# A change to a kernel

A Trainium2 kernel in raw Bass for eight cores. Each change is traced through the code before it is run; then its result is given, and at the end why.

## The inputs

From the reference program:

~~~python
kernel_name = 'mk_rec_standalone_d1_rec_r8_442ca6'
~~~

The reference program's inputs, by name, type and shape, before any split over the cores:

~~~text
r_input_ids: int32 [2048, 64]
L0_rec_item_emb: float32 [25001, 64]
L0_rec_pos_emb: float32 [64, 64]
L0_rec_ln1_g: float32 [2, 64]
L0_rec_ln1_b: float32 [2, 64]
L0_rec_Wq: float32 [2, 64, 64]
L0_rec_bq: float32 [2, 64]
L0_rec_Wk: float32 [2, 64, 64]
L0_rec_bk: float32 [2, 64]
L0_rec_Wv: float32 [2, 64, 64]
L0_rec_bv: float32 [2, 64]
L0_rec_ln2_g: float32 [2, 64]
L0_rec_ln2_b: float32 [2, 64]
L0_rec_W1: float32 [2, 64, 64]
L0_rec_b1: float32 [2, 64]
L0_rec_W2: float32 [2, 64, 64]
L0_rec_b2: float32 [2, 64]
L0_rec_lnf_g: float32 [64]
L0_rec_lnf_b: float32 [64]
L0_rec_out_item_emb: float32 [25000, 64]
~~~

## The kernel

This version passes the check below. Parts that the changes do not touch are left out, as marked.

~~~python
from contextlib import ExitStack
import concourse.bass as bass
from concourse import mybir
F32 = mybir.dt.float32
BF16 = mybir.dt.bfloat16
I32 = mybir.dt.int32
ALU = mybir.AluOpType
ACT = mybir.ActivationFunctionType
AX = mybir.AxisListType.X
P = 128
CORES = 8
LANES = 4
WIDE = 2
TILES = 8
PAIRS = TILES // 2
# ... lines 16 to 24 left out
    def at(self, n, *name):
        return n * self.per_pass + self.index[name]
# ... lines 27 to 33 left out
def recommender(nc, ids, item_emb, pos_emb, wqT, wkT, wv, w1, w2, cols, rows, out_emb, const, out):
    B, S = ids.shape
    NI, D = item_emb.shape
    NO = out_emb.shape[0]
    MASK_ID = NI - 1
    assert S == 64 and D == 64 and B % P == 0
    BATCH = 16 * LANES
    PASSES = B // BATCH
    T = B * S // P
    GROUPS = B // P
    TQ = T // P if T >= P else 1
# ... lines 45 to 54 stand in the diff
    RAWS = 4
    EL = 4
    PIECE = 4 * EL
# ... lines 58 to 64 stand in the diff
            return ctx.enter_context(nc.semaphore(name))
        hid = ctx.enter_context(nc.sbuf_tensor("s_hid", [P, B], F32))
        embT = ctx.enter_context(nc.sbuf_tensor("s_embT", [P, HALF], F32))
        outs_all = ctx.enter_context(nc.sbuf_tensor("s_outs", [P, SBUFS * 2 * NSL], F32))
        outs = [outs_all[:, b * 2 * NSL:(b + 1) * 2 * NSL] for b in range(SBUFS)]
        raw = [outs_all[:, b * 1024:(b + 1) * 1024].rearrange("p (a f) -> p a f", f=D) for b in range(RAWS)]
        ph1 = ctx.enter_context(ExitStack())
        def sb(name, shape, dt=F32):
            return ph1.enter_context(nc.sbuf_tensor("s_" + name, shape, dt))
        ident = sb("ident", [P, P])
# ... lines 75 to 82 left out
        bd = {k: sb("bd_" + k, [P, P]) for k in ("m", "w1", "w2", "w1b", "w2b")}
# ... lines 84 to 89 left out
        col = sb("col", [P, cols.shape[1]])
# ... lines 91 to 99 left out
        last_all = sb("last_all", [P, PASSES])
        LN = range(LANES)
        GR = range(LANES // WIDE)
        work = sb("work", [P, 14, 512])
        def slot(i):
            return work[:, i, :]
        def tiles(i):
            return work[:, i, :].rearrange("p (t f) -> p t f", f=D)
        tokens = sb("tokens", [P, SEQS, TILES, D])
# ... lines 109 to 115 left out
        VG = sb("VG", [P, LANES, PAIRS, P])
# ... lines 117 to 120 left out
        def S2N(u, n):
            spare = u < WIDE and n % 2
            return (S2Nb[:, u, :] if spare else S2[:, LANES + u, :]).rearrange("p (t f) -> p t f", f=D)
        cstage = S2[:, 0:5, :].rearrange("p a f -> p (a f)")
        idf, idn = S2[:, 5, 0:P], S2[:, 5, P:2 * P]
        ids_in = S2[:, 5, 2 * P:3 * P].bitcast(I32)
        wq_d = S2[0:D, 6, 0:256].rearrange("p (l f) -> p l f", l=2)
        wk_s = S2[0:D, 6, 256:512].rearrange("p (l f) -> p l f", l=2)
# ... lines 129 to 141 stand in the diff
        st = {k: sb("st_" + k, [P, LANES, TILES]) for k in
              ("max", "den", "rden", "rq", "qs", "qsr", "qtok", "qrow")}
        kflag = [sb(f"kflag{g}", [P, LANES, 32]) for g in GR]
# ... lines 145 to 163 left out
        X2 = ph1.enter_context(nc.sbuf_tensor("s_X2", [P, PASSES, D], F32))
        pl = [ph1.enter_context(nc.psum_tensor(f"pl{u}", [P, 512], F32)) for u in LN]
        pr = ph1.enter_context(nc.psum_tensor("pr", [P, 512], F32))
        pm = ph1.enter_context(nc.psum_tensor("pm", [P, 512], F32))
        po = [ph1.enter_context(nc.psum_tensor(f"po{i}", [P, 512], F32)) for i in range(2)]
        AT_Q, AT_XL, AT_T, AT_G = P, P + WIDE * TILES, 2 * P, 3 * P
# ... lines 170 to 194 left out
        pe_g = [sem(f"pe_g{g}") for g in GR]
        dve_row = sem("dve_row")
# ... lines 197 to 208 left out
        PL = [Steps(pe_g[g], pe_steps) for g in GR]
        DR = Steps(dve_row, [("now",), ("kept",), ("xlm",), ("abn",)] + norm_steps("_a")
# ... lines 211 to 217 left out
        dve_end = sem("dve_end")
        act_end = sem("act_end")
        pe_end = sem("pe_end")
        DE = Steps(dve_end, end_steps)
        AE = Steps(act_end, [("yT",), ("hT",), ("fin",)])
        PE = Steps(pe_end, [("yT",), ("h",), ("o",), ("z",), ("fin",)])
        product = sem("product")
        banks = [po[0], po[1], pl[0], pl[1], pl[2], pl[3]]
# ... lines 226 to 237 stand in the diff
        def bc(ap, w=D):
            return ap.unsqueeze(2).broadcast_to([ap.shape[0], ap.shape[1], w])
        zeros = [bd["m"], bd["w1"], bd["w2"], bdv, bdg, bd["w1b"], bd["w2b"], last_i, G2B, bv3, BLK[0], BLK[1], P2T,
                 kflag[0], kflag[1], LT, X2]
        CLEARED = len(zeros) + 1
        CLEARED_ALL = CLEARED + 2 * LANES
# ... lines 244 to 280 left out
        def load_raw(act, load):
            n, items = emb_parts(load)
# ... lines 283 to 286 left out
        def table_pe(pe, rounds):
            for r in rounds:
                load, e = ROUNDS[r]
                n, items = emb_parts(load)
# ... lines 291 to 298 left out
        def table_act(act, rounds):
            for r in rounds:
                load, e = ROUNDS[r]
                n, items = emb_parts(load)
# ... lines 303 to 415 left out
        def all_set(engine):
            engine.wait_ge(loaded, 16 * LOADS)
            engine.wait_ge(cleared, CLEARED_ALL)
            engine.wait_ge(set_act, SET_ACT)
            engine.wait_ge(const_set, len(CW) - 1)
            engine.wait_ge(set_dve, SET_DVE)
            engine.wait_ge(idflag_made, 1)
        def sequence_made(engine, n, u):
            engine.wait_ge(seq_made, (n * LANES + u + 1) * (TILES // PER))
        def flat(tile, lo=0, hi=512):
            return tile.rearrange("p t f -> p (t f)")[:, lo:hi] if len(tile.shape) == 3 else tile[:, lo:hi]
        def turn(bank, tile, pairs=PAIRS):
            for x in range(pairs):
                m = nc.tensor.transpose(bank[:, x * P:(x + 1) * P], flat(tile, x * P, (x + 1) * P), ident[:])
            return m
# ... lines 431 to 530 stand in the diff
            if first is not None:
                g, n = first
                lanes = [(v, g * WIDE + v) for v in range(WIDE)]
            if second is not None:
                g2, n2 = second
                lanes2 = [(v, g2 * WIDE + v) for v in range(WIDE)]
            if second is not None:
                for v, u in lanes2:
                    pe.wait_ge(dve_g[g2], DL[g2].at(n2, "prob", v))
                    turn(pl[u], XN[u]).then_inc(pe_g[g2], 1)
            if first is not None:
                for v, u in lanes:
# ... lines 543 to 545 left out
                    turn(pl[u], SEQ(n, u)).then_inc(pe_g[g], 1)
            if rows is not None:
                for gg in GR:
                    pe.wait_ge(dve_g[gg], DL[gg].at(rows, "last", 1))
                if first is not None:
                    pe.wait_ge(dve_g[1 - g], DL[1 - g].at(n, "qs"))
                for u in LN:
# ... lines 553 to 560 stand in the diff
                        m = nc.tensor.matmul(pr[32 * u:32 * u + 32, 0:P], P2T[:, x, 32 * u:32 * u + 32],
                                             S2N(u, done)[:, 2 * x:2 * x + 2, :].rearrange("p t f -> p (t f)"),
# ... lines 563 to 569 stand in the diff
                    for t in range(TILES):
                        ab, x = t % 2, t // 2
# ... lines 572 to 577 stand in the diff
                    pe.wait_ge(dve_g[g], DL[g].at(n, "hat1", v))
                    turn(pl[u], XN[u]).then_inc(pe_g[g], 1)
                pe.wait_ge(dve_z[g], DZ[g].at(n, "kflag"))
                if rows is not None:
                    pe.wait_ge(dve_row, DR.at(rows, "xlm"))
                elif g == 1:
                    pe.wait_ge(dve_g[0], DL[0].at(n, "qs"))
                elif n > 0:
                    pe.wait_ge(dve_g[1], DL[1].at(n - 1, "qs"))
                if done is not None:
                    pe.wait_ge(dve_row, DR.at(done, "g2"))
                nc.tensor.transpose(pm[:, 0:P], kflag[g][:].rearrange("p u t -> p (u t)"), ident[:]).then_inc(pe_g[g], 1)
# ... lines 590 to 607 stand in the diff
                    nc.tensor.matmul(pl[u][:], bd["m"][:], QT[u][:], start=True, stop=True).then_inc(pe_g[g], 1)
# ... lines 609 to 615 stand in the diff
                for x in range(PAIRS):
                    m = nc.tensor.matmul(pl[u][:, x * P:(x + 1) * P], KT[u][:, x * P:(x + 1) * P], bdv[:],
                                         start=False, stop=(x == PAIRS - 1), skip_group_check=True)
                m.then_inc(pe_g[g], 1)
# ... lines 620 to 627 left out
            def scores(v, u):
# ... lines 629 to 633 left out
                for k in range(TILES):
                    for ab in range(2):
                        h = slice(64 * ab, 64 * ab + 64)
                        m = nc.tensor.matmul(pl[u][h, k * S:(k + 1) * S], G[v][h, k * S:(k + 1) * S], KT[u][h, k * S:(k + 1) * S],
                                             start=False, stop=(k == TILES - 1), skip_group_check=True)
                m.then_inc(pe_g[g], 1)
            if first is not None:
                values(*lanes[0])
                values(*lanes[1])
# ... lines 643 to 660 stand in the diff
                m.then_inc(pe_row, 1)
            if second is not None:
# ... lines 663 to 670 stand in the diff
            if second is not None:
# ... lines 672 to 680 stand in the diff
                    nc.tensor.matmul(pl[u][:], bd["w2"][:], KT[u][:], start=True, stop=True).then_inc(pe_g[g2], 1)
            if second is not None:
                for v, u in lanes2:
                    pe.wait_ge(dve_g[g2], DL[g2].at(n2, "seq2", v))
# ... lines 685 to 697 stand in the diff
            if second is not None:
                g2, n2 = second
                lanes2 = [(v, g2 * WIDE + v) for v in range(WIDE)]
                for v, u in lanes2:
                    act.wait_ge(pe_g[g2], PL[g2].at(n2, "pT", v))
                    for s in range(2):
                        h = slice(64 * s, 64 * s + 64)
                        nc.scalar.activation(BLK[v][h, :, h], pl[u][h, :].rearrange("p (k i) -> p k i", i=S),
                                             ACT.Copy).then_inc(act_g[g2], 1)
            if first is not None:
                g, n = first
                lanes = [(v, g * WIDE + v) for v in range(WIDE)]
                for v, u in lanes:
# ... lines 711 to 721 stand in the diff
                    nc.scalar.activation(QT[u][:], pl[u][:], ACT.Identity, scale=col[:, 0:1], bias=col[:, 1:2]).then_inc(act_g[g], 1)
# ... lines 723 to 751 stand in the diff
            if first is not None:
# ... lines 753 to 776 stand in the diff
            elif name == "diff":
                m = nc.vector.tensor_tensor(b["diff"], e(1), e(4), ALU.subtract)
            elif name == "m2":
                m = nc.vector.tensor_tensor(b["m2"], e(2), e(5), ALU.add)
            elif name == "spread":
                dve.wait_ge(sem, at("diff"))
                m = nc.vector.scalar_tensor_tensor(out=b["diff"], in0=b["diff"], scalar=16.0, in1=b["diff"], op0=ALU.mult, op1=ALU.mult)
            elif name == "var64":
                dve.wait_ge(sem, at("spread"))
                m = nc.vector.scalar_tensor_tensor(out=b["m2"], in0=b["m2"], scalar=64 * EPS, in1=b["diff"], op0=ALU.add, op1=ALU.add)
            elif name == "seed":
                dve.wait_ge(sem, at("var64"))
                m = nc.vector.tensor_scalar(b["rho"].bitcast(I32), b["m2"].bitcast(I32), -0.5, SEED, ALU.mult, ALU.add)
            elif name == "half":
                dve.wait_ge(sem, at("seed"))
                m = nc.vector.scalar_tensor_tensor(out=b["tmp"], in0=b["rho"], scalar=-1.0 / 18, in1=b["rho"], op0=ALU.mult, op1=ALU.mult)
            elif name == "times":
                dve.wait_ge(sem, at("half"))
                m = nc.vector.tensor_tensor(b["tmp"], b["tmp"], b["m2"], ALU.mult)
            elif name == "newton":
                dve.wait_ge(sem, at("times"))
                m = nc.vector.scalar_tensor_tensor(out=b["rho"], in0=b["tmp"], scalar=1.5, in1=b["rho"], op0=ALU.add, op1=ALU.mult)
            elif name == "e1":
                dve.wait_ge(sem, at("newton"))
                m = nc.vector.scalar_tensor_tensor(out=b["tmp"], in0=b["rho"], scalar=1.0 / 9, in1=b["m2"], op0=ALU.mult, op1=ALU.mult)
            elif name == "e2":
                dve.wait_ge(sem, at("e1"))
                m = nc.vector.tensor_tensor(b["tmp"], b["tmp"], b["rho"], ALU.mult)
            elif name == "poly":
                dve.wait_ge(sem, at("e2"))
                m = nc.vector.scalar_tensor_tensor(out=b["tmp"], in0=b["tmp"], scalar=-10.0 / 3, in1=b["tmp"], op0=ALU.add, op1=ALU.mult)
            else:
                dve.wait_ge(sem, at("poly"))
                m = nc.vector.scalar_tensor_tensor(out=b["rstd"], in0=b["tmp"], scalar=5.0, in1=b["rho"], op0=ALU.add, op1=ALU.mult)
            m.then_inc(sem, 1)
        def half_dve(dve, first=None, second=None, zero=None, rows=None, done=None, end=None, slices={}, table=((), ())):
# ... lines 813 to 818 left out
                    nc.vector.scalar_tensor_tensor(out=XN[u][:], in0=bc(sz["sum"][:, u, 1, :]), scalar=-0.5, in1=SEQ(n, u),
                                                   op0=ALU.mult, op1=ALU.add).then_inc(dve_g[g], 1)
                for v, u in lanes:
                    dve.wait_ge(dve_g[g], DL[g].at(n, "cen1", v))
                    nc.vector.tensor_tensor(XN[u][:], XN[u][:], bc(sz["rstd"][:, u, 1, :]), ALU.mult).then_inc(dve_g[g], 1)
# ... lines 824 to 852 left out
                nc.vector.scalar_tensor_tensor(out=XN[u][:], in0=bc(sz["sum"][:, u, 0, :]), scalar=-0.5,
                                               in1=pl[u][:].rearrange("p (t f) -> p t f", f=D),
                                               op0=ALU.mult, op1=ALU.add).then_inc(dve_g[g2], 1)
            def scale(v, u):
                dve.wait_ge(dve_g[g2], DL[g2].at(n2, "cen2", v))
                nc.vector.tensor_tensor(XN[u][:], XN[u][:], bc(sz["rstd"][:, u, 0, :]), ALU.mult).then_inc(dve_g[g2], 1)
# ... lines 859 to 882 left out
            def softmax_weights(v, u):
# ... lines 884 to 890 left out
                nc.vector.tensor_tensor(XN[u][:], XN[u][:], bc(st["rq"][:, u, :]), ALU.mult).then_inc(dve_g[g], 1)
            def next_layer(v, u):
                dve.wait_ge(pe_g[g2], PL[g2].at(n2, "o", v))
                nc.vector.scalar_tensor_tensor(out=S2T[u], in0=pl[u][:], scalar=col[:, 8:9], in1=QT[u],
                                               op0=ALU.add, op1=ALU.add).then_inc(dve_g[g2], 1)
            def last_tokens():
                dve.wait_ge(dve_g[g2], DL[g2].at(n2, "seq2", WIDE - 1))
                if n2 > 0:
                    dve.wait_ge(pe_row, PR.at(n2 - 1, "xl"))
                for ab in range(2):
                    h = slice(64 * ab, 64 * ab + 64)
# ... lines 902 to 908 stand in the diff
                token_stats(*lanes0[1])
            if done is not None:
                dve.wait_ge(pe_row, PR.at(done, "a2"))
                dve.wait_ge(dve_row, DR.at(done, "rb"))
                nc.vector.tensor_scalar(A2[:], pr[:, 0:D], rs["ra"][:, 0:1], None, ALU.mult).then_inc(dve_row, 1)
                dve.wait_ge(dve_row, DR.at(done, "a2a"))
                nc.vector.scalar_tensor_tensor(out=A2[:], in0=pr[:, D:P], scalar=rs["rb"][:, 0:1], in1=A2[:],
                                               op0=ALU.mult, op1=ALU.add).then_inc(dve_row, 1)
            if rows is not None:
                nc.vector.tensor_copy(last_now[:], last_all[:, bass.ds(rows, 1)]).then_inc(dve_row, 1)
                nc.vector.tensor_copy(kept_now[:], kept_all[:, bass.ds(rows * (LANES * TILES), LANES * TILES)]).then_inc(dve_row, 1)
                dve.wait_ge(pe_row, PR.at(rows, "xl"))
                dve.wait_ge(dve_row, DR.at(rows, "now"))
                nc.vector.tensor_scalar(XLM[:], pm[:, AT_XL:AT_XL + D], last_now[:, 0:1], None, ALU.mult).then_inc(dve_row, 1)
                dve.wait_ge(dve_row, DR.at(rows, "xlm"))
                nc.vector.bn_stats(rbn[:], XLM[:]).then_inc(dve_row, 1)
                dve.wait_ge(dve_row, DR.at(rows, "abn"))
# ... lines 926 to 942 stand in the diff
            if done is not None:
                dve.wait_ge(pe_row, PR.at(done, "o2"))
                nc.vector.tensor_tensor(X2a[:], pr[:, P:P + D], row[:, 2, :], ALU.add).then_inc(dve_row, 1)
                dve.wait_ge(dve_row, DR.at(done, "x2a"))
                nc.vector.scalar_tensor_tensor(out=X2[:, bass.ds(done, 1), :].rearrange("p n f -> p (n f)"), in0=X2a[:],
                                               scalar=rs["qm"][:, 0:1], in1=Q2[:], op0=ALU.mult, op1=ALU.add).then_inc(dve_row, 1)
            if rows is not None:
                nc.vector.tensor_scalar(rs["mean"][:], rs["sum"][:], 0.5, None, ALU.mult).then_inc(dve_row, 1)
            if second is not None:
                dve.wait_ge(dve_g[g2], DL[g2].at(n2, "bn2", WIDE - 1))
# ... lines 953 to 981 left out
            if zero is not None:
                nc.vector.tensor_scalar(kflag[g0][:, 0:WIDE, 0:TILES], sz["sum"][:, of_group, 1, :], 0.0, None, ALU.is_equal).then_inc(dve_z[g0], 1)
# ... lines 984 to 986 left out
            if rows is not None:
                dve.wait_ge(pe_row, PR.at(rows, "g2"))
                nc.vector.scalar_tensor_tensor(out=G2B[:, :, 0:16], in0=pm[:, AT_G:AT_G + P].rearrange("p (u r) -> p u r", r=32)[:, :, 0:16],
                                               scalar=cbias[:, 1:2], in1=abrow[:].rearrange("p (u r) -> p u r", r=32)[:, :, 0:16],
                                               op0=ALU.add, op1=ALU.mult).then_inc(dve_row, 1)
# ... lines 992 to 1000 stand in the diff
                                               op0=ALU.is_equal, op1=ALU.max).then_inc(dve_row, 1)
            if first is not None:
                shifted_scores(*lanes[0])
            if rows is not None:
                dve.wait_ge(pe_row, PR.at(rows, "flag"))
                nc.vector.tensor_reduce(rs["max"][:], pr[:], AX, ALU.max).then_inc(dve_row, 1)
                dve.wait_ge(dve_row, DR.at(rows, "max"))
                nc.vector.tensor_scalar(rs["negmax"][:], rs["max"][:], -1.0, None, ALU.mult).then_inc(dve_row, 1)
# ... lines 1009 to 1019 left out
            if rows is not None:
                dve.wait_ge(act_row, AR.at(rows, "exp"))
                nc.vector.reciprocal(rs["rden"][:], rs["den"][:]).then_inc(dve_row, 1)
                dve.wait_ge(dve_row, DR.at(rows, "rden"))
                nc.vector.tensor_tensor(rs["ra"][:], rs["rden"][:], ab01[:, 0:1], ALU.mult).then_inc(dve_row, 1)
                nc.vector.tensor_tensor(rs["rb"][:], rs["rden"][:], ab01[:, 1:2], ALU.mult).then_inc(dve_row, 1)
                dve.wait_ge(pe_row, PR.at(rows, "p2T"))
                kn = kept_now[:].rearrange("p (u t) -> p u t", u=LANES).unsqueeze(2).broadcast_to([P, LANES, 2, TILES])
                for x in range(PAIRS):
# ... lines 1029 to 1046 stand in the diff
            half(engine, first=(1, 0), second=(0, 0), zero=(0, 1), table=share(2))
            half(engine, first=(0, 1), second=(1, 0), zero=(1, 1), table=share(3))
# ... lines 1049 to 1070 stand in the diff
            def _(pool):
                setup_pool(pool)
                table_rows = pool.to_reg(NI)
# ... lines 1074 to 1083 left out
                def place(j):
# ... lines 1085 to 1089 left out
                    nc.gpsimd.tensor_tensor(here, here, bc(kept_all[:, j * PER:(j + 1) * PER]), ALU.mult).then_inc(seq_made, 1)
# ... lines 1091 to 1097 left out
            def _(act):
                setup_act(act)
                all_set(act)
# ... lines 1101 to 1107 stand in the diff
                all_set(pe)
                all_halves(half_pe, pe)
                multiply(pe, TAIL)
            @block.vector
            def _(dve):
# ... lines 1113 to 1119 stand in the diff
    half, i = p // 64, p % 64
    ident = np.eye(P)
    key = np.arange(512)
# ... lines 1123 to 1127 left out
    used = (p % 32) < 16
# ... lines 1129 to 1144 left out
    rows = np.stack([x["ln1_g"][0], x["ln1_b"][0], x["bv"][0], x["ln1_g"][1], x["ln1_b"][1], x["bv"][1]])
# ... lines 1146 to 1161 left out
~~~

## The check

Each version is built for the chip and then run in the instruction-level simulator with its race detector on. The run must end, and the outputs must be finite and agree with the reference within bounds. A version can fail by a data race, a semaphore race, a deadlock, NaN or inf, wrong values, a read of memory that it has not written, or a refusal by the build. The simulator fills memory that was never written with NaN and refuses most reads of bytes that still belong to an earlier tile.

## Change 1, to the kernel above

~~~diff
--- before.py
+++ after.py
@@ -45,10 +45,10 @@
     TR = min(T, P)
     HALF = NO // 2
     NSL = 500
-    SLICES = NO // NSL
-    STORES = GROUPS * SLICES // 2
+    WINDOW = 4 * NSL
+    ITEMS = -(-NO // WINDOW)
+    STORES = PASSES * ITEMS
     SBUFS = 7
-    PG = P // BATCH
     SEQS = LANES * PASSES
     PER = 2
     LAG = 4
@@ -58,7 +58,7 @@
     CHUNK = P * PIECE
     RAW_LOADS = -(-NO // CHUNK)
     ROUNDS = [(k, e) for k in range(RAW_LOADS) for e in range(2) if e == 0 or (k + 1) * CHUNK <= NO]
-    assert HALF % NSL == 0 and (NO % CHUNK) % (2 * EL) == 0 and (NO % CHUNK) // (2 * EL) <= P
+    assert NO % WINDOW in (0, WINDOW // 2) and (NO % CHUNK) % (2 * EL) == 0 and (NO % CHUNK) // (2 * EL) <= P
     ctx = ExitStack()
     with ctx:
         def sem(name):
@@ -129,13 +129,13 @@
         bvt = S2[:, 7, 0:256].rearrange("p (k f) -> p k f", f=D)
         row0 = S2[:, 7, 256:256 + 3 * D].rearrange("p (k f) -> p k f", f=D)
         bvb = S2[:, 5, 3 * P:3 * P + 3 * D // 2].bitcast(BF16).rearrange("p (k f) -> p k f", f=D)
-        ends = VG[:, 0:2].rearrange("p u x f -> p (u x f)")
-        GP = PG * D
-        cenE = ends[:, 0:GP].rearrange("p (t f) -> p t f", f=D)
-        yTE, hTE, zE = (ends[:, i * GP:(i + 1) * GP] for i in (1, 2, 3))
-        zmE = ends[:, 4 * GP:5 * GP].rearrange("p (t f) -> p t f", f=D)
-        hatE = slot(7)[:, 0:2 * GP].rearrange("p (t f) -> p t f", f=2 * D)
-        finE = slot(7)[:, 2 * GP:4 * GP]
+        ends = tokens[:, 0:3].rearrange("p n t f -> p (n t f)")
+        cenE, zmE = ends[:, 0:D], ends[:, D:2 * D]
+        hatE = ends[:, P:2 * P]
+        finE = ends[:, 2 * P:3 * P]
+        yTE, hTE, zE = (ends[0:D, i * P:(i + 1) * P] for i in (3, 4, 5))
+        ebn = sb("ebn", [P, 6])
+        es = {k: sb("es_" + k, [P, 1]) for k in ("sum", "diff", "m2", "rho", "tmp", "rstd")}
         bn = sb("bn", [P, LANES, 2, TILES, 6])
         sz = {k: sb("sz_" + k, [P, LANES, 2, TILES]) for k in
               ("sum", "diff", "m2", "rho", "tmp", "rstd")}
@@ -226,12 +226,15 @@
         left = [sem(f"left{b}") for b in range(len(banks))]
         stored = [sem(f"stored{b}") for b in range(SBUFS)]
         LAST = PASSES - 1
-        EARLY = 2 * 19
+        TURN_TWO, TURN_THREE = ITEMS + 6, 2 * ITEMS
         home, used = [], [0] * len(banks)
-        for item in range(GROUPS * SLICES):
-            b = item % 4 if item < EARLY else (item - EARLY + 2) % len(banks)
-            used[b] += 1
-            home.append((b, used[b]))
+        for item in range(STORES):
+            pair = 0 if item < TURN_TWO else item % 2 if item < TURN_THREE else item % 3
+            used[2 * pair] += 1
+            used[2 * pair + 1] += 1
+            home.append((2 * pair, used[2 * pair]))
+        first_two = next(i for i in range(STORES) if home[i][0] == 2)
+        first_three = next(i for i in range(STORES) if home[i][0] == 4)
         ids_tiles = ids.rearrange("b s -> (b s)").rearrange("(q r p) -> r q p", r=TR, p=P)
         ids_rows = ids.rearrange("b s -> (b s)").rearrange("(c x a p) -> c a x p", x=PAIRS, a=2, p=P)
         ids_last = ids.rearrange("(n u t s) j -> u s t n j", u=LANES, t=TILES, s=2)
@@ -431,100 +434,98 @@
         def end_pe(pe, c, step):
             if step == "yT":
                 pe.wait_ge(dve_end, DE.at(c, "hatb"))
-                m = nc.tensor.transpose(pm[:, 0:GP], cenE.rearrange("p t f -> p (t f)"), ident[:])
+                m = nc.tensor.transpose(pr[0:D, 0:P], cenE, ident[:])
             elif step == "h":
                 pe.wait_ge(act_end, AE.at(c, "yT"))
-                m = nc.tensor.matmul(pm[:, 0:GP], bd["w1b"][:], yTE, start=True, stop=True)
+                m = nc.tensor.matmul(pr[0:D, 0:P], bd["w1b"][0:D, 0:D], yTE, start=True, stop=True)
             elif step == "o":
                 pe.wait_ge(act_end, AE.at(c, "hT"))
-                m = nc.tensor.matmul(pm[:, 0:GP], bd["w2b"][:], hTE, start=True, stop=True)
+                m = nc.tensor.matmul(pr[0:D, 0:P], bd["w2b"][0:D, 0:D], hTE, start=True, stop=True)
             elif step == "z":
                 pe.wait_ge(dve_end, DE.at(c, "z"))
-                m = nc.tensor.transpose(pm[:, 0:GP], zE, ident[:])
+                m = nc.tensor.transpose(pr[:, 0:D], zE, ident[0:D, 0:D])
             else:
                 pe.wait_ge(dve_end, DE.at(c, "hatc"))
-                for i in range(PG):
-                    m = nc.tensor.transpose(pm[:, i * P:(i + 1) * P], hatE[:, i, :], ident[:])
+                m = nc.tensor.transpose(pr[:, 0:P], hatE, ident[:])
             m.then_inc(pe_end, 1)
         def end_act(act, c, step):
             act.wait_ge(pe_end, PE.at(c, {"hT": "h"}.get(step, step)))
             if step == "yT":
-                m = nc.scalar.activation(yTE, pm[:, 0:GP], ACT.Identity, scale=col[:, 9:10], bias=col[:, 10:11])
+                m = nc.scalar.activation(yTE, pr[0:D, 0:P], ACT.Identity, scale=col[0:D, 9:10], bias=col[0:D, 10:11])
             elif step == "hT":
-                m = nc.scalar.activation(hTE, pm[:, 0:GP], ACT.Relu, bias=col[:, 7:8])
+                m = nc.scalar.activation(hTE, pr[0:D, 0:P], ACT.Relu, bias=col[0:D, 7:8])
             else:
-                m = nc.scalar.activation(finE, pm[:, 0:PG * P], ACT.Identity, scale=col[:, 12:13], bias=col[:, 13:14])
+                m = nc.scalar.activation(finE, pr[:, 0:P], ACT.Identity, scale=col[:, 12:13], bias=col[:, 13:14])
             m.then_inc(act_end, 1)
         def end_norm(dve, c, k, rows_in):
-            for t in range(PG):
-                m = nc.vector.bn_stats(bn[:, 0, 0, t, :], rows_in[:, t, :])
-            m.then_inc(dve_end, 1)
+            nc.vector.bn_stats(ebn[:], rows_in).then_inc(dve_end, 1)
             dve.wait_ge(dve_end, DE.at(c, "bn" + k))
             for name in CHAIN:
-                norm_step(dve, name, {q: sz[q][:, 0, 0, 0:PG] for q in sz}, lambda i: bn[:, 0, 0, 0:PG, i],
+                norm_step(dve, name, {q: es[q][:] for q in es}, lambda i: ebn[:, i:i + 1],
                           dve_end, lambda step: DE.at(c, step + "_" + k))
-            nc.vector.scalar_tensor_tensor(out=cenE, in0=bc(sz["sum"][:, 0, 0, 0:PG]), scalar=-0.5, in1=rows_in,
-                                           op0=ALU.mult, op1=ALU.add).then_inc(dve_end, 1)
+            dve.wait_ge(dve_end, DE.at(c, "rstd_" + k))
+            nc.vector.tensor_scalar(es["sum"][:], es["sum"][:], 0.5, None, ALU.mult).then_inc(dve_end, 1)
             dve.wait_ge(dve_end, DE.at(c, "cen" + k))
-            rstd = bc(sz["rstd"][:, 0, 0, 0:PG])
             if k == "b":
-                nc.vector.tensor_tensor(cenE, cenE, rstd, ALU.mult).then_inc(dve_end, 1)
+                nc.vector.tensor_scalar(cenE, rows_in, es["sum"][:, 0:1], es["rstd"][:, 0:1], ALU.subtract, ALU.mult).then_inc(dve_end, 1)
             else:
-                nc.vector.tensor_tensor(hatE.rearrange("p t (k f) -> p t k f", f=D),
-                                        cenE.unsqueeze(2).broadcast_to([P, PG, 2, D]),
-                                        rstd.unsqueeze(2).broadcast_to([P, PG, 2, D]), ALU.mult).then_inc(dve_end, 1)
+                nc.vector.tensor_scalar(hatE.rearrange("p (k f) -> p k f", f=D), rows_in.unsqueeze(1).broadcast_to([P, 2, D]),
+                                        es["sum"][:, 0:1], es["rstd"][:, 0:1], ALU.subtract, ALU.mult).then_inc(dve_end, 1)
         def end_dve(dve, c, step):
             if step == "b":
-                if c == 0:
-                    dve.wait_ge(pe_g[0], PL[0].at(LAST, "s2N", WIDE - 1))
-                dve.wait_ge(dve_row, DR.at(PG * c + PG - 1, "x2"))
-                end_norm(dve, c, "b", X2[:, PG * c:PG * c + PG, :])
+                dve.wait_ge(dve_row, DR.at(c, "x2"))
+                end_norm(dve, c, "b", X2[:, c, :])
             elif step == "z":
                 dve.wait_ge(pe_end, PE.at(c, "o"))
-                nc.vector.scalar_tensor_tensor(out=zE, in0=pm[:, 0:GP], scalar=col[:, 11:12], in1=yTE,
+                nc.vector.scalar_tensor_tensor(out=zE, in0=pr[0:D, 0:P], scalar=col[0:D, 11:12], in1=yTE,
                                                op0=ALU.add, op1=ALU.add).then_inc(dve_end, 1)
             elif step == "c":
                 dve.wait_ge(pe_end, PE.at(c, "z"))
-                nc.vector.tensor_tensor(zmE, pm[:, 0:GP].rearrange("p (t f) -> p t f", f=D),
-                                        bc(last_all[:, PG * c:PG * c + PG]), ALU.mult).then_inc(dve_end, 1)
+                nc.vector.tensor_scalar(zmE, pr[:, 0:D], last_all[:, c:c + 1], None, ALU.mult).then_inc(dve_end, 1)
                 dve.wait_ge(dve_end, DE.at(c, "zm"))
                 end_norm(dve, c, "c", zmE)
             else:
                 dve.wait_ge(act_end, AE.at(c, "fin"))
-                for i in range(PG):
-                    n = c * PG + i
-                    m = nc.vector.tensor_copy(hid[:, n * BATCH:(n + 1) * BATCH].rearrange("p (u t s) -> p u s t", u=LANES, s=2),
-                                              finE[:, i * P:(i + 1) * P].rearrange("p (u s t) -> p u s t", u=LANES, t=TILES)[:, :, 0:2, :])
-                m.then_inc(dve_end, 1)
-        def multiply(pe, group):
-            for k in group:
-                c, j, half = k // SLICES, k % SLICES // 2, k % 2
+                nc.vector.tensor_copy(hid[:, c * BATCH:(c + 1) * BATCH].rearrange("p (u t s) -> p u s t", u=LANES, s=2),
+                                      finE.rearrange("p (u s t) -> p u s t", u=LANES, t=TILES)[:, :, 0:2, :]).then_inc(dve_end, 1)
+        def window(k):
+            c, at = k // ITEMS, k % ITEMS * WINDOW
+            return c, at, min(WINDOW, NO - at) // 4
+        def multiply(pe, items):
+            for k in items:
+                c, at, w = window(k)
                 b, use = home[k]
-                if k % SLICES == 0:
+                if k % ITEMS == 0:
                     pe.wait_ge(dve_end, DE.at(c, "hid"))
                     pe.wait_ge(emb_put, len(ROUNDS))
-                if k == 0:
+                if k == first_two:
                     pe.wait_ge(act_g[0], AL[0].at(LAST, "s2N", WIDE - 1))
-                if k == EARLY:
+                if k == first_three:
                     pe.wait_ge(act_g[1], AL[1].at(LAST, "s2N", WIDE - 1))
                 if use > 1:
                     pe.wait_ge(left[b], use - 1)
-                at = slice(half * D, half * D + D)
-                nc.tensor.matmul(banks[b][:, 0:NSL], hid[at, c * P:(c + 1) * P], embT[at, j * NSL:(j + 1) * NSL],
-                                 start=True, stop=True).then_inc(product, 1)
-        def leave(engine, group):
-            for k in group:
+                    pe.wait_ge(left[b + 1], use - 1)
+                for half in range(2):
+                    for odd in range(2):
+                        h = slice(odd * D, odd * D + D)
+                        m = nc.tensor.matmul(banks[b + odd][half * BATCH:half * BATCH + BATCH, 0:w], hid[h, c * BATCH:(c + 1) * BATCH],
+                                             embT[h, at // 2 + half * w:at // 2 + half * w + w], start=True, stop=True, skip_group_check=True)
+                        if half == 1:
+                            m.then_inc(product, 1)
+        def leave(engine, items, odds=range(2)):
+            for k in items:
+                c, at, w = window(k)
                 b, use = home[k]
-                q = k // 2
-                if q >= SBUFS:
-                    engine.wait_ge(stored[q % SBUFS], 16 * (q // SBUFS))
-                engine.wait_ge(product, k + 1)
-                to = outs[q % SBUFS].rearrange("p (n h) -> p n h", h=2)[:, :, k % 2]
-                if engine is nc.scalar:
-                    m = nc.scalar.activation(to, banks[b][:, 0:NSL], ACT.Copy)
-                else:
-                    m = nc.vector.tensor_copy(to, banks[b][:, 0:NSL])
-                m.then_inc(left[b], 1)
+                if k >= SBUFS:
+                    engine.wait_ge(stored[k % SBUFS], 16 * (k // SBUFS))
+                for odd in odds:
+                    engine.wait_ge(product, 2 * k + odd + 1)
+                    to = outs[k % SBUFS][:, 0:2 * w].rearrange("p (n h) -> p n h", h=2)[:, :, odd]
+                    if engine is nc.scalar:
+                        m = nc.scalar.activation(to, banks[b + odd][:, 0:w], ACT.Copy)
+                    else:
+                        m = nc.vector.tensor_copy(to, banks[b + odd][:, 0:w])
+                    m.then_inc(left[b + odd], 1)
         def half_pe(pe, first=None, second=None, zero=None, rows=None, done=None, end=None, slices={}, table=((), ())):
             def point(name):
                 return slices.get(name, ())
@@ -553,8 +554,8 @@
                     m = nc.tensor.matmul(pm[32 * u:32 * u + 32, AT_XL:AT_XL + D], LT[:, u, :], dupI[:], start=True, stop=True)
                 m.then_inc(pe_row, 1)
             table_pe(pe, table[0])
-            if done is not None:
-                multiply(pe, point("a2"))
+            multiply(pe, point("a"))
+            if done is not None:
                 pe.wait_ge(dve_row, DR.at(done, "p2T", PAIRS - 1))
                 for u in LN:
                     for x in range(PAIRS):
@@ -563,7 +564,7 @@
                                              start=(x == 0), stop=(x == PAIRS - 1), skip_group_check=True)
                 m.then_inc(pe_row, 1)
             if end is not None:
-                end_pe(pe, end, "yT")
+                end_pe(pe, end, "fin")
             if second is not None:
                 for v, u in lanes2:
                     pe.wait_ge(act_g[g2], AL[g2].at(n2, "pB", v))
@@ -572,6 +573,7 @@
                         m = nc.tensor.matmul(pl[u][64 * ab:64 * ab + 64, x * P:(x + 1) * P], VG[:, u, x, D * ab:D * ab + D], BLK[v][:, t, :],
                                              start=True, stop=True, skip_group_check=True)
                     m.then_inc(pe_g[g2], 1)
+            multiply(pe, point("b"))
             if first is not None:
                 for v, u in lanes:
                     pe.wait_ge(act_g[g], AL[g].at(n, "keyT", v))
@@ -590,18 +592,11 @@
             if done is not None:
                 pe.wait_ge(dve_row, DR.at(done, "a2"))
                 nc.tensor.transpose(pr[0:D, 0:P], A2[:], ident[:]).then_inc(pe_row, 1)
-            if end is not None:
-                multiply(pe, point("h"))
-                end_pe(pe, end, "h")
+            multiply(pe, point("c"))
             if second is not None:
                 for v, u in lanes2:
                     pe.wait_ge(dve_g[g2], DL[g2].at(n2, "res1", v))
                     turn(pl[u], RES[u]).then_inc(pe_g[g2], 1)
-            if end is not None:
-                multiply(pe, point("o"))
-                end_pe(pe, end, "o")
-                multiply(pe, point("z"))
-                end_pe(pe, end, "z")
             if first is not None:
                 for v, u in lanes:
                     pe.wait_ge(act_g[g], AL[g].at(n, "qT", v))
@@ -609,7 +604,7 @@
             if done is not None:
                 pe.wait_ge(act_row, AR.at(done, "a2T"))
                 nc.tensor.matmul(pr[:, P:P + D], rT[:], wv2[:], start=True, stop=True).then_inc(pe_row, 1)
-                multiply(pe, point("o2"))
+            multiply(pe, point("d"))
             def values(v, u):
                 pe.wait_ge(act_g[g], AL[g].at(n, "g", v))
                 nc.tensor.matmul(pl[u][:], ones_b[:], bv3[:], start=True, stop=False, skip_group_check=True)
@@ -643,18 +638,20 @@
                 query_sums()
                 scores(*lanes[0])
             table_pe(pe, table[1])
+            multiply(pe, point("e"))
             if rows is not None:
                 pe.wait_ge(dve_row, DR.at(rows, "q"))
                 if first is not None:
                     pe.wait_ge(dve_g[g], DL[g].at(n, "qs"))
-                multiply(pe, point("q"))
                 nc.tensor.transpose(pm[0:D, AT_T:AT_T + P], Q2[:], ident[:]).then_inc(pe_row, 1)
             if first is not None:
                 scores(*lanes[1])
+            multiply(pe, point("f"))
             if rows is not None:
                 pe.wait_ge(act_row, AR.at(rows, "qT"))
                 nc.tensor.matmul(pm[:, AT_G:AT_G + P], m2dup[:], rT[:], start=True, stop=True).then_inc(pe_row, 1)
-                multiply(pe, point("s2"))
+                if end is not None:
+                    pe.wait_ge(act_end, AE.at(end, "fin"))
                 pe.wait_ge(dve_row, DR.at(rows, "g2"))
                 for u in LN:
                     m = nc.tensor.matmul(pr[32 * u:32 * u + 32, :], G2B[:, u, :], S2T[u][:], start=True, stop=False, skip_group_check=True)
@@ -663,8 +660,10 @@
                 for v, u in lanes2:
                     pe.wait_ge(dve_g[g2], DL[g2].at(n2, "hat2", v))
                     turn(pl[u], XN[u]).then_inc(pe_g[g2], 1)
-            if rows is not None:
-                multiply(pe, point("flag"))
+            if done is not None:
+                end_pe(pe, done, "yT")
+            multiply(pe, point("g"))
+            if rows is not None:
                 pe.wait_ge(dve_row, DR.at(rows, "flag2"))
                 nc.tensor.matmul(pr[:], rsel[:], flag2[:], start=False, stop=False, skip_group_check=True)
                 nc.tensor.matmul(pr[:], maskid[:], other[:], start=False, stop=True, skip_group_check=True).then_inc(pe_row, 1)
@@ -672,9 +671,9 @@
                 for v, u in lanes2:
                     pe.wait_ge(act_g[g2], AL[g2].at(n2, "yT", v))
                     nc.tensor.matmul(pl[u][:], bd["w1"][:], QT[u][:], start=True, stop=True).then_inc(pe_g[g2], 1)
-            if end is not None:
-                multiply(pe, point("fin"))
-                end_pe(pe, end, "fin")
+            if done is not None:
+                end_pe(pe, done, "h")
+            multiply(pe, point("h"))
             if second is not None:
                 for v, u in lanes2:
                     pe.wait_ge(act_g[g2], AL[g2].at(n2, "hT", v))
@@ -685,13 +684,16 @@
                     for x in range(PAIRS):
                         m = nc.tensor.transpose(pl[u][:, x * P:(x + 1) * P], S2T[u][:, x * P:(x + 1) * P], ident[:])
                     m.then_inc(pe_g[g2], 1)
-            if rows is not None:
-                multiply(pe, point("p2T"))
+            if done is not None:
+                end_pe(pe, done, "o")
+                end_pe(pe, done, "z")
+            multiply(pe, point("i"))
+            if rows is not None:
                 pe.wait_ge(act_row, AR.at(rows, "exp"))
                 for x in range(PAIRS):
                     m = nc.tensor.transpose(pr[:, x * P:(x + 1) * P], P2[:, x * P:(x + 1) * P], ident[:])
                 m.then_inc(pe_row, 1)
-            multiply(pe, point("rest"))
+            multiply(pe, point("j"))
         def half_act(act, first=None, second=None, zero=None, rows=None, done=None, end=None, slices={}, table=((), ())):
             def point(name):
                 return slices.get(name, ())
@@ -711,11 +713,10 @@
                     act.wait_ge(pe_g[g], PL[g].at(n, "keyT", v))
                     nc.scalar.activation(KT[u][:], pl[u][:], ACT.Copy).then_inc(act_g[g], 1)
             table_act(act, table[0])
+            leave(nc.scalar, point("a"))
             if end is not None:
-                for step, at in (("yT", "h"), ("hT", "o")):
-                    end_act(act, end, step)
-                    leave(nc.scalar, point(at))
-                leave(nc.scalar, point("z"))
+                end_act(act, end, "fin")
+            leave(nc.scalar, point("b"))
             if first is not None:
                 for v, u in lanes:
                     act.wait_ge(pe_g[g], PL[g].at(n, "hatT", v))
@@ -723,29 +724,31 @@
                 act.wait_ge(pe_g[g], PL[g].at(n, "kflagT"))
                 nc.scalar.activation(kflagT[g][:], pm[:, 0:P], ACT.Copy).then_inc(act_g[g], 1)
             if done is not None:
-                leave(nc.scalar, point("a2"))
                 act.wait_ge(pe_row, PR.at(done, "a2T"))
                 nc.scalar.activation(rT[:], pr[0:D, 0:P], ACT.Copy).then_inc(act_row, 1)
-                leave(nc.scalar, point("o2"))
+            leave(nc.scalar, point("c"))
             if first is not None:
                 for v, u in lanes:
                     act.wait_ge(pe_g[g], PL[g].at(n, "g", v))
                     nc.scalar.activation(G[v][:], pl[u][:], ACT.Identity, bias=cbias[:, 0:1]).then_inc(act_g[g], 1)
+            leave(nc.scalar, point("d"))
             if first is not None:
                 for v, u in lanes:
                     act.wait_ge(pe_g[g], PL[g].at(n, "v", v))
                     nc.scalar.activation(VG[:, u].rearrange("p x f -> p (x f)"), pl[u][:], ACT.Copy).then_inc(act_g[g], 1)
             table_act(act, table[1])
-            if rows is not None:
-                leave(nc.scalar, point("q"))
+            leave(nc.scalar, point("e"))
+            if rows is not None:
                 act.wait_ge(pe_row, PR.at(rows, "qT"))
                 nc.scalar.activation(rT[:], pm[0:D, AT_T:AT_T + P], ACT.Copy).then_inc(act_row, 1)
-                leave(nc.scalar, point("s2"))
-                leave(nc.scalar, point("flag"))
+            leave(nc.scalar, point("f"))
             if second is not None:
                 for v, u in lanes2:
                     act.wait_ge(pe_g[g2], PL[g2].at(n2, "yT", v))
                     nc.scalar.activation(QT[u][:], pl[u][:], ACT.Identity, scale=col[:, 2:3], bias=col[:, 3:4]).then_inc(act_g[g2], 1)
+            if done is not None:
+                end_act(act, done, "yT")
+            leave(nc.scalar, point("g"))
             def weights_exp(v, u):
                 act.wait_ge(dve_g[g], DL[g].at(n, "shift", v))
                 nc.scalar.activation(XN[u][:], XN[u][:], ACT.Exp).then_inc(act_g[g], 1)
@@ -753,24 +756,24 @@
                 weights_exp(*lanes[0])
                 if rows is None:
                     weights_exp(*lanes[1])
-            if end is not None:
-                leave(nc.scalar, point("fin"))
-                end_act(act, end, "fin")
+            leave(nc.scalar, point("h"))
             if second is not None:
                 for v, u in lanes2:
                     act.wait_ge(pe_g[g2], PL[g2].at(n2, "h", v))
                     nc.scalar.activation(KT[u][:], pl[u][:], ACT.Relu, bias=col[:, 4:5]).then_inc(act_g[g2], 1)
             if first is not None and rows is not None:
                 weights_exp(*lanes[1])
-            if rows is not None:
-                leave(nc.scalar, point("p2T"))
+            if done is not None:
+                end_act(act, done, "hT")
+            leave(nc.scalar, point("i"))
+            if rows is not None:
                 act.wait_ge(dve_row, DR.at(rows, "negmax"))
                 nc.scalar.activation(P2[:], pr[:], ACT.Exp, bias=rs["negmax"][:, 0:1], accum_out=rs["den"][:, 0:1]).then_inc(act_row, 1)
             if second is not None:
                 for v, u in lanes2:
                     act.wait_ge(pe_g[g2], PL[g2].at(n2, "s2N", v))
                     nc.scalar.activation(flat(S2N(u, n2)), pl[u][:], ACT.Copy).then_inc(act_g[g2], 1)
-            leave(nc.scalar, point("rest"))
+            leave(nc.scalar, point("j"))
         def norm_step(dve, name, b, e, sem, at):
             if name == "sum":
                 m = nc.vector.tensor_tensor(b["sum"], e(1), e(4), ALU.add)
@@ -902,7 +905,7 @@
                     nc.vector.tensor_copy(LT[h, mine2, 0:16].rearrange("p u (s x a) -> p u s x a", s=2, a=2)[:, :, :, :, ab],
                                           S2[h, mine2, :].rearrange("p u (x s k) -> p u s x k", s=2, k=S)[:, :, :, :, S - 1]).then_inc(dve_g[g2], 1)
             if end is not None:
-                end_dve(dve, end, "b")
+                end_dve(dve, end, "c")
             if zero is not None:
                 token_stats(*lanes0[0])
             if zero is not None:
@@ -926,17 +929,15 @@
                 row_chain(0)
                 row_chain(1)
                 row_chain(2)
+            if end is not None:
+                end_dve(dve, end, "hid")
             if second is not None:
                 residual(*lanes2[0])
                 row_chain(3)
                 residual(*lanes2[1])
                 row_chain(4)
-                if end is not None:
-                    end_dve(dve, end, "z")
                 attention_stats(*lanes2[0], chain=5)
                 attention_stats(*lanes2[1], chain=9)
-            elif end is not None:
-                end_dve(dve, end, "z")
             elif rows is not None:
                 for i in range(3, len(CHAIN)):
                     row_chain(i)
@@ -992,9 +993,8 @@
             if second is not None:
                 scale(*lanes2[0])
                 scale(*lanes2[1])
-            if end is not None:
-                end_dve(dve, end, "c")
-                end_dve(dve, end, "hid")
+            if done is not None:
+                end_dve(dve, done, "b")
             if rows is not None:
                 dve.wait_ge(pe_row, PR.at(rows, "s2"))
                 nc.vector.scalar_tensor_tensor(out=flag2[:], in0=pr[:], scalar=0.0, in1=idflag[:, rows, :],
@@ -1029,18 +1029,18 @@
                     nc.vector.tensor_tensor(P2T[:, x, :].rearrange("p (u s t) -> p u s t", u=LANES, t=TILES)[:, :, 0:2, :],
                                             pr[:, x * P:(x + 1) * P].rearrange("p (u s t) -> p u s t", u=LANES, t=TILES)[:, :, 0:2, :],
                                             kn, ALU.mult).then_inc(dve_row, 1)
-        def cut(*counts, at):
+            if done is not None:
+                end_dve(dve, done, "z")
+        def spread(points, at):
             slices = {}
-            for name, count in counts:
-                slices[name] = range(at, at + count)
-                at += count
+            for i, name in enumerate(points):
+                slices[name] = range(at + i, at + i + 1)
             return slices
         SHARE = 5
         def share(i):
             mine = range(min(i * SHARE, len(ROUNDS)), min(i * SHARE + SHARE, len(ROUNDS)))
             return mine[0:2], mine[2:]
-        TAIL = range(SLICES, GROUPS * SLICES)
-        EVEN, ODD = TAIL[0::2], TAIL[1::2]
+        TAIL = range(LAST * ITEMS, STORES)
         def all_halves(half, engine):
             half(engine, zero=(0, 0), table=share(0))
             half(engine, first=(0, 0), zero=(1, 0), table=share(1))
@@ -1049,22 +1049,24 @@
             half(engine, first=(1, 1), second=(0, 1), zero=(0, 2), rows=0, table=share(4))
             for n in range(1, LAST - 1):
                 half(engine, first=(0, n + 1), second=(1, n), zero=(1, n + 1), done=n - 1)
-                half(engine, first=(1, n + 1), second=(0, n + 1), zero=(0, n + 2), rows=n)
-            half(engine, first=(0, LAST), second=(1, LAST - 1), zero=(1, LAST), done=LAST - 2)
-            half(engine, first=(1, LAST), second=(0, LAST), rows=LAST - 1)
-            half(engine, second=(1, LAST), done=LAST - 1, end=0, slices=cut(("rest", 16), at=0))
-            half(engine, rows=LAST, slices=cut(("q", 0), ("s2", 3), ("flag", 3), ("p2T", 4), ("rest", 2), at=16))
-            half(engine, done=LAST, slices=cut(("a2", 2), ("o2", 8), at=28))
-            half(engine, end=1, slices=cut(("h", 1), ("o", 1), ("z", 1), ("fin", 5), ("rest", 4), at=38))
+                half(engine, first=(1, n + 1), second=(0, n + 1), zero=(0, n + 2), rows=n, end=n - 1, slices=spread("bcdegi", 0))
+            half(engine, first=(0, LAST), second=(1, LAST - 1), zero=(1, LAST), done=LAST - 2, slices=spread("abcdehj", 6))
+            half(engine, first=(1, LAST), second=(0, LAST), rows=LAST - 1, end=LAST - 2, slices=spread("bcdegi", ITEMS))
+            half(engine, second=(1, LAST), done=LAST - 1, slices=spread("abcdehj", ITEMS + 6))
+            half(engine, rows=LAST, end=LAST - 1, slices=spread("bdfghi", 2 * ITEMS))
+            half(engine, done=LAST, slices=spread("abcdefj", 2 * ITEMS + 6))
+            half(engine, end=LAST)
         with nc.Block() as block:
             @block.sync
             def _(sp):
                 setup_sp(sp)
-                for q in range(STORES):
-                    for item in (2 * q, 2 * q + 1):
-                        sp.wait_ge(left[home[item][0]], home[item][1])
-                    c, at = 2 * q // SLICES, 2 * q % SLICES * NSL
-                    sp.dma_start(out[c * P:(c + 1) * P, at:at + 2 * NSL], outs[q % SBUFS]).then_inc(stored[q % SBUFS], 16)
+                for k in range(STORES):
+                    c, at, w = window(k)
+                    b, use = home[k]
+                    for odd in range(2):
+                        sp.wait_ge(left[b + odd], use)
+                    sp.dma_start(out[c * BATCH:(c + 1) * BATCH, at:at + 4 * w].rearrange("u (h i) -> h u i", h=2),
+                                 outs[k % SBUFS][:, 0:2 * w]).then_inc(stored[k % SBUFS], 16)
                 for b in range(SBUFS):
                     sp.wait_ge(stored[b], 16 * len(range(b, STORES, SBUFS)))
             @block.gpsimd
@@ -1101,7 +1103,7 @@
                 for load in range(RAWS):
                     load_raw(act, load)
                 all_halves(half_act, act)
-                leave(nc.scalar, EVEN)
+                leave(nc.scalar, TAIL, odds=range(0, 1))
             @block.tensor
             def _(pe):
                 setup_pe(pe)
@@ -1113,7 +1115,7 @@
                 setup_dve(dve)
                 all_set(dve)
                 all_halves(half_dve, dve)
-                leave(nc.vector, ODD)
+                leave(nc.vector, TAIL, odds=range(1, 2))
 def _constants():
     import numpy as np
     p = np.arange(P)
~~~

### Trace

1. Hunks in order.
   - Constants: SLICES, EARLY and PG go. WINDOW, ITEMS and STORES=PASSES*ITEMS come.
   - Assert: `NO % WINDOW`.
   - End buffers move from VG and slot(7) to `tokens[:, 0:3]`, with new `ebn` and `es`.
   - `home` gives bank pairs (po), (pl0,pl1), (pl2,pl3).
   - End steps work on one pass of 64 users and use `pr`, not `pm`.
   - `multiply`/`leave` take a window over two banks.
   - half_pe/act: new points a..j. Steps yT,h,o,z move to the `done` half, and c,fin,hid to the `end` half.
   - `spread`, the all_halves schedule, SP stores, and a TAIL split by parity.

2. Sizes. The old cuts add to 16+12+10+12=50 slices, so NO=25000, and GROUPS=2 gives B=256, PASSES=4, LAST=3. WINDOW=2000, ITEMS=13, and 25000%2000=1000=WINDOW/2, so the assert holds. STORES=52. The last window has w=250, the others w=500.

3. Does every item run once? n=1 only: `bcdegi` 0–5. Then `abcdehj` 6–12, `bcdegi` 13–18, `abcdehj` 19–25, `bdfghi` 26–31, `abcdefj` 32–38. TAIL is range(39,52). All 52 run, in order on PE and ACT.

4. Mapping. The old code put embT[half, m] at output column 2m+half. The new code has m=at/2+half*w+n and stores at 2n+odd in row half*64+u, which gives column at+2*half*w+2n+odd. The store views the output as `"u (h i) -> h u i"` with i=2w: column at+h*2w+i. These agree. For the last window, at=24000, m ends at 12500, inside embT.

5. Store operand: destination [2,64,2w], source [128,2w]. Element counts and order agree, and the source keeps its partitions in dim 0. Whether the builder demands equal shapes is not visible. A slowest dim of 2 may cut the engine count; that costs speed only.

6. Matmuls: K=64 at rows 64*odd, M=64 at columns 64*half, bank b+odd. Could two row tiles meet in one bank? The bank index uses `odd`, so each bank sees one row tile. `start=True` clears only the written quadrants, as the Trainium skill's PSUM page says, so half 1 does not disturb half 0. Product increments on half 1 of each parity: 2k+1, then 2k+2. Matmuls complete in program order (the TensorE page), so half 0 is covered.

7. Banks. First odd item ≥19 is 19, pair 1; it waits AL[0] s2N of LAST, issued by ACT in the preceding half, and the current half's `second` uses pl2,pl3. 26%3=2, so first_three=26, waiting AL[1] s2N issued in the previous half. After that only pm and pr serve the rows. Items 0–18 use po, which the table rounds use; 25 rounds are spread by share(0..4) and item 0 waits `emb_put` for 25. Printed attention steps use pl, pr and pm.

8. outs: leave k≥7 waits stored[k%7]≥16*(k//7); item 7 waits 16, item 51 waits 16*7. The raw loads that share outs_all are consumed before emb_put is full, and `product` follows that wait. In TAIL, ACT writes parity 0 from bank b and DVE parity 1 from b+1: different banks, different words, separate `left` semaphores. PE waits both before reuse and SP waits both before the store.

9. End step counts. end_norm still increments bn, each chain step, cen, hat, so DE indices stand. Issue order per pass stays norm b, z, zm, norm c, hid. The name `"rstd_" + k` is in left-out lines, but norm_step addresses the other chain steps the same way through DE.at. Mean: sum of two half means times 0.5, then (x-mean)*rstd. The wait on cen covers both scalar reads.

10. Shapes: cenE [128,64] transposes to pr[0:64,0:128]; w1b/w2b blocks are [64,64]; zE [64,128] transposes to pr[:,0:64] with ident[0:64,0:64]; hatE [128,128]; hid takes 64 columns from finE. All fit. Two pointer scalars are both fp32 SBUF. The DVE op has one PSUM input in `z` and `zm`. Added space is a few small tensors.

11. Do the end buffers overwrite live tokens? The used range is 768 words: sequences 0 and 1, pass 0 lanes 0 and 1. The first write is hatb of pass 0, behind `DR.at(0,"x2")`, in the half with first=(0,2). Pass 0 has then gone through its `first` and `second` halves and its rows. ACT and PE users follow hatb by semaphores. The SEQ definition is left out; `sequence_made` counts n*LANES+u.

12. Reuse of end buffers. cenE(c+1) follows z(c), after PE yT(c). finE(c+1) follows hatc(c+1), which DVE issues after hid(c). hTE(c+1) follows z(c), which waited for PE o(c). Closed.

13. pr. In a done half: a2, a2T, o2, DVE x2a, x2, hatb, PE yT; then ACT yT, PE h, ACT hT, PE o, DVE z, PE z. In the next half DVE zm reads it, PE fin waits hatc, ACT fin reads. Then s2 overwrites pr: the inserted `pe.wait_ge(act_end, AE.at(end, "fin"))` orders it. Every reader is covered.

14. Deadlock, end half. DVE `c` needs PE z, issued in the previous half. DVE rows need xl, which PE issues before fin. DVE `hid` needs ACT fin, needs PE fin, needs hatc, already issued. PE item 0 at b needs hid; nothing DVE does before hid needs PE past b.
    ACT leaves b before hatT, c before G, d after G and before v, e after v. PE has b before hat1, c before g, d before values, e after values. PE i precedes p2T; ACT i precedes exp. Consistent.

15. Deadlock, done half. PE yT follows the hat2 turns, and DVE `b` follows scale. PE h needs ACT yT, placed before weights_exp. ACT h-leave needs PE item h, issued before w2. ACT hT follows Relu; PE o follows the s2N turns. PE z needs DVE z at the end of the DVE half; PE behind it has only i and j. ACT s2N follows hT and its PE turns precede o. done=LAST has items a–f before yT on both engines, j after. No cycle.

16. Removed waits: `pe_g[0] s2N` in end_dve guarded VG reuse, now gone with that alias. The k==0 s2N wait guarded pl banks and moved to item 19.

17. Weighing. No fault was found on the printed lines. A new access is fin in pr before the s2 matmuls, closed by the act_end wait. Remaining doubt: the 3-D against 2-D store and the unseen SEQ and step names. A pass is forecast.

Verdict before the run: it passes the check (chance of passing: 80 in 100).

### Result

The version passed the check. It also gave the right result on a Trainium2 chip.

## Why change 1 passed

A near version failed with a data race:

~~~text
PsumBankConflict: PSUM bank conflict (core 0): DVE READ(pm) and the earlier PE WRITE(pm) both use PSUM bank 5, partitions 0-31, and nothing orders them: the earlier instruction is PE instruction #764 and engine DVE is only synchronized with PE instructions through #763.
Prior Instruction I-2365 :  PE Matmult wait:S[dve_end]>=16 out=[dt.float32@pm_set+384:[[512, 64], [1, 128]]] in=[dt.float32@s_ident_set:[[128, 128], [1, 128]], dt.float32@s_tokens_set:[[8192, 128], [1, 64]]] start_tensor_calc=True stop_tensor_calc=True is_transpose=True tile_size=(128, 64) tile_position=(0, 0)  update:S[pe_end]++1
[cut]
~~~

From that version to this one (the hunks that bear on the fault; 13 others are left out):

~~~diff
--- before.py
+++ after.py
@@ -432,30 +432,29 @@
                 m = nc.tensor.transpose(bank[:, x * P:(x + 1) * P], flat(tile, x * P, (x + 1) * P), ident[:])
             return m
-        AT_E, AT_Z = AT_G, AT_XL
         def end_pe(pe, c, step):
             if step == "yT":
                 pe.wait_ge(dve_end, DE.at(c, "hatb"))
-                m = nc.tensor.transpose(pm[0:D, AT_E:AT_E + P], cenE, ident[:])
+                m = nc.tensor.transpose(pr[0:D, 0:P], cenE, ident[:])
             elif step == "h":
                 pe.wait_ge(act_end, AE.at(c, "yT"))
-                m = nc.tensor.matmul(pm[0:D, AT_E:AT_E + P], bd["w1b"][0:D, 0:D], yTE, start=True, stop=True)
+                m = nc.tensor.matmul(pr[0:D, 0:P], bd["w1b"][0:D, 0:D], yTE, start=True, stop=True)
             elif step == "o":
                 pe.wait_ge(act_end, AE.at(c, "hT"))
-                m = nc.tensor.matmul(pm[0:D, AT_E:AT_E + P], bd["w2b"][0:D, 0:D], hTE, start=True, stop=True)
+                m = nc.tensor.matmul(pr[0:D, 0:P], bd["w2b"][0:D, 0:D], hTE, start=True, stop=True)
             elif step == "z":
                 pe.wait_ge(dve_end, DE.at(c, "z"))
-                m = nc.tensor.transpose(pm[:, AT_Z:AT_Z + D], zE, ident[0:D, 0:D])
+                m = nc.tensor.transpose(pr[:, 0:D], zE, ident[0:D, 0:D])
             else:
                 pe.wait_ge(dve_end, DE.at(c, "hatc"))
-                m = nc.tensor.transpose(pm[:, AT_E:AT_E + P], hatE, ident[:])
+                m = nc.tensor.transpose(pr[:, 0:P], hatE, ident[:])
             m.then_inc(pe_end, 1)
         def end_act(act, c, step):
             act.wait_ge(pe_end, PE.at(c, {"hT": "h"}.get(step, step)))
             if step == "yT":
-                m = nc.scalar.activation(yTE, pm[0:D, AT_E:AT_E + P], ACT.Identity, scale=col[0:D, 9:10], bias=col[0:D, 10:11])
+                m = nc.scalar.activation(yTE, pr[0:D, 0:P], ACT.Identity, scale=col[0:D, 9:10], bias=col[0:D, 10:11])
             elif step == "hT":
-                m = nc.scalar.activation(hTE, pm[0:D, AT_E:AT_E + P], ACT.Relu, bias=col[0:D, 7:8])
+                m = nc.scalar.activation(hTE, pr[0:D, 0:P], ACT.Relu, bias=col[0:D, 7:8])
             else:
-                m = nc.scalar.activation(finE, pm[:, AT_E:AT_E + P], ACT.Identity, scale=col[:, 12:13], bias=col[:, 13:14])
+                m = nc.scalar.activation(finE, pr[:, 0:P], ACT.Identity, scale=col[:, 12:13], bias=col[:, 13:14])
             m.then_inc(act_end, 1)
         def end_norm(dve, c, k, rows_in):
@@ -479,9 +478,9 @@
             elif step == "z":
                 dve.wait_ge(pe_end, PE.at(c, "o"))
-                nc.vector.scalar_tensor_tensor(out=zE, in0=pm[0:D, AT_E:AT_E + P], scalar=col[0:D, 11:12], in1=yTE,
+                nc.vector.scalar_tensor_tensor(out=zE, in0=pr[0:D, 0:P], scalar=col[0:D, 11:12], in1=yTE,
                                                op0=ALU.add, op1=ALU.add).then_inc(dve_end, 1)
             elif step == "c":
                 dve.wait_ge(pe_end, PE.at(c, "z"))
-                nc.vector.tensor_scalar(zmE, pm[:, AT_Z:AT_Z + D], last_all[:, c:c + 1], None, ALU.mult).then_inc(dve_end, 1)
+                nc.vector.tensor_scalar(zmE, pr[:, 0:D], last_all[:, c:c + 1], None, ALU.mult).then_inc(dve_end, 1)
                 dve.wait_ge(dve_end, DE.at(c, "zm"))
                 end_norm(dve, c, "c", zmE)
@@ -566,5 +565,5 @@
                 m.then_inc(pe_row, 1)
             if end is not None:
-                end_pe(pe, end, "yT")
+                end_pe(pe, end, "fin")
             if second is not None:
                 for v, u in lanes2:
@@ -657,4 +651,6 @@
                 pe.wait_ge(act_row, AR.at(rows, "qT"))
                 nc.tensor.matmul(pm[:, AT_G:AT_G + P], m2dup[:], rT[:], start=True, stop=True).then_inc(pe_row, 1)
+                if end is not None:
+                    pe.wait_ge(act_end, AE.at(end, "fin"))
                 pe.wait_ge(dve_row, DR.at(rows, "g2"))
                 for u in LN:
@@ -665,4 +661,6 @@
                     pe.wait_ge(dve_g[g2], DL[g2].at(n2, "hat2", v))
                     turn(pl[u], XN[u]).then_inc(pe_g[g2], 1)
+            if done is not None:
+                end_pe(pe, done, "yT")
             multiply(pe, point("g"))
             if rows is not None:
@@ -905,5 +906,5 @@
                                           S2[h, mine2, :].rearrange("p u (x s k) -> p u s x k", s=2, k=S)[:, :, :, :, S - 1]).then_inc(dve_g[g2], 1)
             if end is not None:
-                end_dve(dve, end, "b")
+                end_dve(dve, end, "c")
             if zero is not None:
                 token_stats(*lanes0[0])
@@ -995,6 +994,6 @@
                 scale(*lanes2[0])
                 scale(*lanes2[1])
-            if end is not None:
-                end_dve(dve, end, "c")
+            if done is not None:
+                end_dve(dve, done, "b")
             if rows is not None:
                 dve.wait_ge(pe_row, PR.at(rows, "s2"))
~~~

The rule comes from the message and the Trainium skill's PSUM page: two engines may not touch one bank in the same partitions unless something orders them, whatever the columns.

In the near version PE #764 is `end_pe` step "yT". It waits `dve_end` >= 16, which is "hatb" of pass 0 (bn, 13 chain steps, cen, hat), and writes `pm` from column 384. The near version's schedule is not printed, but the fault fits a half with both `rows` and `end`. DVE issues `hatb` first, then reads `pm[:, AT_XL:AT_XL + D]` into `XLM` after waiting only for "xl". Being synchronised through #763 fits "xl" as the PE instruction before #764. The message cuts off the reader, so `XLM` is the likely one. Separate columns did not help.

Here the end steps use `pr`, and yT to z move to the `done` half. yT waits `hatb`, which DVE issues after its reads of `pr` for `A2` and `X2a`. In the `rows` half only "fin" remains. It waits `hatc`, which follows DVE's read of `pr` for `zmE`, and it does not touch `pm`.

In the new sharing the s2 matmuls overwrite `pr` after ACT reads it for `finE`. `pe.wait_ge(act_end, AE.at(end, "fin"))` orders that. The version without this wait was not run.

The trace in hindsight. The forecast was right. Step 13 decided it: it follows `pr` from a2 to s2 and names the added `act_end` wait. It did not say why `pm` was unsafe for these steps. Recounted: 50 slices, 13 windows, 52 stores, items 0–38 in the halves and 39–51 in TAIL, 25 table rounds, first uses of the pl pairs at 19 and 26. Step 11 rested on the left-out `SEQ`, step 9 on left-out step names, and step 8's claim about the raw loads on left-out table code. The result settles the doubt about the store's shapes and those names, and the chip run also gave the right values.

To carry over. When steps of one chain are moved into a PSUM bank that another chain uses, list every read and write of that bank by each engine, columns ignored, across the halves too, and find what orders each pair of accesses by two engines to the same partitions.
